# Deeper software pipeline in the per-tile loop: a longer lag for the weighted-sum matmuls, reordered vector steps, and the tile-finishing tasks moved to later slots with uniform task counting

A Trainium2 kernel in raw Bass, reviewed for correctness before it was run.

## The reference

~~~python
import numpy as np
import jax
import jax.numpy as jnp
def _softmax(x, axis=-1):
    return jax.nn.softmax(x, axis=axis)
def _gelu(x):
    return jax.nn.gelu(x, approximate=True)
def _silu(x):
    return jax.nn.silu(x)
def _sigmoid(x):
    return jax.nn.sigmoid(x)
def _layernorm(x, axis=-1, eps=1e-05):
    m = jnp.mean(x, axis=axis, keepdims=True)
    v = jnp.var(x, axis=axis, keepdims=True)
    return (x - m) / jnp.sqrt(v + eps)
def _scatter_add(tgt, idx, src, axis=0):
    return tgt.at[idx].add(src)
def _segment_sum(src, seg, n):
    return jax.ops.segment_sum(src, seg, n)
kernel_name = 'mk_rec_standalone_d1_rec_r8_b88c2e'
def setup_inputs(seed: int=0):
    np.random.seed(seed)
    _w = jnp.asarray
    def _rec_inputs():
        import jax
        import jax.numpy as jnp
        _rk = jax.random.key(seed)
        r_user = jax.random.randint(jax.random.fold_in(_rk, 1), (2048, 1), 16, 49993, jnp.int32)
        r_item = jnp.stack([jax.random.randint(jax.random.fold_in(jax.random.fold_in(_rk, 2), 0), (2048,), 1, 1000, jnp.int32), jax.random.randint(jax.random.fold_in(jax.random.fold_in(_rk, 2), 1), (2048,), 1, 1000, jnp.int32), jax.random.randint(jax.random.fold_in(jax.random.fold_in(_rk, 2), 2), (2048,), 0, 1000, jnp.int32)], axis=1)
        r_rec_his = jax.random.randint(jax.random.fold_in(_rk, 3), (2048, 200, 3), 0, 1000, jnp.int32)
        return (r_user, r_item, r_rec_his)
    r_user, r_item, r_rec_his = _rec_inputs()
    def _L0_rec_setup():
        import jax, jax.numpy as jnp
        import numpy as np
        B, L = (256, 200)
        D_FEAT = 32
        E = 3 * D_FEAT
        U = 64
        HID_ATT = 36
        H1, H2 = (200, 80)
        V_USER, V_ITEM = (6250, 1000)
        EPS = 1e-08
        def _dice(x, alpha, gamma, beta):
            mean = jnp.mean(x, axis=0, keepdims=True)
            var = jnp.var(x, axis=0, ddof=1, keepdims=True)
            xn = (x - mean) / jnp.sqrt(var + EPS) * gamma + beta
            p = jax.nn.sigmoid(xn)
            return alpha * (1.0 - p) * xn + p * xn
        key = jax.random.key(seed)
        ks = jax.random.split(key, 24)
        f = jax.random.normal
        inp = {'user': jax.random.randint(ks[0], (B, 1), 0, V_USER), 'item': jax.random.randint(ks[1], (B, 3), 0, V_ITEM), 'rec_his': jax.random.randint(ks[2], (B, L, 3), 0, V_ITEM), 'table_user': f(ks[3], (V_USER, U), dtype=jnp.float32) * 0.05, 'table_i1': f(ks[4], (V_ITEM, D_FEAT), dtype=jnp.float32) * 0.05, 'table_i2': f(ks[5], (V_ITEM, D_FEAT), dtype=jnp.float32) * 0.05, 'table_i3': f(ks[6], (V_ITEM, D_FEAT), dtype=jnp.float32) * 0.05, 'w_att1': f(ks[7], (HID_ATT, 4 * E), dtype=jnp.float32) * 0.05, 'b_att1': jnp.zeros((HID_ATT,), jnp.float32), 'w_att2': f(ks[8], (1, HID_ATT), dtype=jnp.float32) * 0.05, 'b_att2': jnp.zeros((1,), jnp.float32), 'w1': f(ks[9], (H1, 2 * E + U), dtype=jnp.float32) * 0.05, 'b1': jnp.zeros((H1,), jnp.float32), 'a1': f(ks[10], (H1,), dtype=jnp.float32) * 0.05, 'g1': jnp.ones((H1,), jnp.float32), 'be1': jnp.zeros((H1,), jnp.float32), 'w2': f(ks[11], (H2, H1), dtype=jnp.float32) * 0.05, 'b2': jnp.zeros((H2,), jnp.float32), 'a2': f(ks[12], (H2,), dtype=jnp.float32) * 0.05, 'g2': jnp.ones((H2,), jnp.float32), 'be2': jnp.zeros((H2,), jnp.float32), 'w3': f(ks[13], (1, H2), dtype=jnp.float32) * 0.05, 'b3': jnp.zeros((1,), jnp.float32)}
        return inp
    _L0_rec_all = _L0_rec_setup()
    _L0_rec_in = {k: v for k, v in _L0_rec_all.items() if k in ('table_user', 'table_i1', 'table_i2', 'table_i3', 'w_att1', 'b_att1', 'w_att2', 'b_att2', 'w1', 'b1', 'a1', 'g1', 'be1', 'w2', 'b2', 'a2', 'g2', 'be2', 'w3', 'b3')}
    del _L0_rec_all
    return {'r_user': r_user, 'r_item': r_item, 'r_rec_his': r_rec_his, 'L0_rec_table_user': _L0_rec_in['table_user'], 'L0_rec_table_i1': _L0_rec_in['table_i1'], 'L0_rec_table_i2': _L0_rec_in['table_i2'], 'L0_rec_table_i3': _L0_rec_in['table_i3'], 'L0_rec_w_att1': _L0_rec_in['w_att1'], 'L0_rec_b_att1': _L0_rec_in['b_att1'], 'L0_rec_w_att2': _L0_rec_in['w_att2'], 'L0_rec_b_att2': _L0_rec_in['b_att2'], 'L0_rec_w1': _L0_rec_in['w1'], 'L0_rec_b1': _L0_rec_in['b1'], 'L0_rec_a1': _L0_rec_in['a1'], 'L0_rec_g1': _L0_rec_in['g1'], 'L0_rec_be1': _L0_rec_in['be1'], 'L0_rec_w2': _L0_rec_in['w2'], 'L0_rec_b2': _L0_rec_in['b2'], 'L0_rec_a2': _L0_rec_in['a2'], 'L0_rec_g2': _L0_rec_in['g2'], 'L0_rec_be2': _L0_rec_in['be2'], 'L0_rec_w3': _L0_rec_in['w3'], 'L0_rec_b3': _L0_rec_in['b3']}
def reference(r_user, r_item, r_rec_his, L0_rec_table_user, L0_rec_table_i1, L0_rec_table_i2, L0_rec_table_i3, L0_rec_w_att1, L0_rec_b_att1, L0_rec_w_att2, L0_rec_b_att2, L0_rec_w1, L0_rec_b1, L0_rec_a1, L0_rec_g1, L0_rec_be1, L0_rec_w2, L0_rec_b2, L0_rec_a2, L0_rec_g2, L0_rec_be2, L0_rec_w3, L0_rec_b3):
    import jax
    import jax.numpy as jnp
    def _L0_rec_ref(user, item, rec_his, table_user, table_i1, table_i2, table_i3, w_att1, b_att1, w_att2, b_att2, w1, b1, a1, g1, be1, w2, b2, a2, g2, be2, w3, b3):
        import jax, jax.numpy as jnp
        import numpy as np
        B, L = (256, 200)
        D_FEAT = 32
        E = 3 * D_FEAT
        U = 64
        HID_ATT = 36
        H1, H2 = (200, 80)
        V_USER, V_ITEM = (6250, 1000)
        EPS = 1e-08
        def _dice(x, alpha, gamma, beta):
            mean = jnp.mean(x, axis=0, keepdims=True)
            var = jnp.var(x, axis=0, ddof=1, keepdims=True)
            xn = (x - mean) / jnp.sqrt(var + EPS) * gamma + beta
            p = jax.nn.sigmoid(xn)
            return alpha * (1.0 - p) * xn + p * xn
        user_emb = table_user[user[:, 0]]
        item_emb = jnp.concatenate([table_i1[item[:, 0]], table_i2[item[:, 1]], table_i3[item[:, 2]]], axis=1)
        ub = jnp.concatenate([table_i1[rec_his[:, :, 0]], table_i2[rec_his[:, :, 1]], table_i3[rec_his[:, :, 2]]], axis=2)
        mask = rec_his[:, :, 0] == 0
        q = jnp.broadcast_to(item_emb[:, None, :], ub.shape)
        att_in = jnp.concatenate([q, ub, q - ub, q * ub], axis=-1)
        h = att_in @ w_att1.T + b_att1
        score = (h @ w_att2.T + b_att2)[..., 0]
        score = jnp.where(mask, 0.0, score)
        browse = jnp.einsum('bl,ble->be', score, ub)
        feat = jnp.concatenate([item_emb, browse, user_emb], axis=-1)
        x = _dice(feat @ w1.T + b1, a1, g1, be1)
        x = _dice(x @ w2.T + b2, a2, g2, be2)
        x = jax.nn.sigmoid(x @ w3.T + b3)
        return x[:, 0]
    y = _L0_rec_ref(r_user, r_item, r_rec_his, L0_rec_table_user, L0_rec_table_i1, L0_rec_table_i2, L0_rec_table_i3, L0_rec_w_att1, L0_rec_b_att1, L0_rec_w_att2, L0_rec_b_att2, L0_rec_w1, L0_rec_b1, L0_rec_a1, L0_rec_g1, L0_rec_be1, L0_rec_w2, L0_rec_b2, L0_rec_a2, L0_rec_g2, L0_rec_be2, L0_rec_w3, L0_rec_b3)
    return y
_drawn_inputs = setup_inputs
def setup_inputs(seed=0):
    import zlib
    import numpy as np
    out = dict(_drawn_inputs(seed))
    spreads = {'L0_rec_b_att1': (0.0, 0.322),
     'L0_rec_b1': (0.0, 0.8),
     'L0_rec_g1': (1.0, 0.2),
     'L0_rec_be1': (0.0, 0.751),
     'L0_rec_b2': (0.0, 0.8),
     'L0_rec_g2': (1.0, 0.6),
     'L0_rec_be2': (0.0, 0.787)}
    factors = {'L0_rec_a1': 7.103, 'L0_rec_a2': 8.0}
    for name, (base, spread) in spreads.items():
        noise = np.random.default_rng([zlib.crc32(name.encode()), seed]).standard_normal(out[name].shape)
        drawn = base * np.exp(spread * noise) if base else spread * noise
        out[name] = jnp.asarray(drawn.astype(out[name].dtype))
    for name, factor in factors.items():
        out[name] = (out[name] * factor).astype(out[name].dtype)
    return out
~~~

## The kernel before

This version passed the check below.

Parts that the change does not touch are left out, as marked.

~~~python
from contextlib import ExitStack
import concourse.bass as bass
from concourse import mybir
F32 = mybir.dt.float32
BF16 = mybir.dt.bfloat16
I32 = mybir.dt.int32
U32 = mybir.dt.uint32
ALU = mybir.AluOpType
ACT = mybir.ActivationFunctionType
AX = mybir.AxisListType
FEAT = (1, 2, 0)
def build(nc, r_user, r_item, r_his, table_user, table_i1, table_i2, table_i3, w_att1, b_att1,
          w_att2, b_att2, w1, b1, a1, g1, be1, w2, b2, a2, g2, be2, w3, b3, out):
    B, HIST, NF = r_his.shape
    V, D = table_i1.shape
    VU, DU = table_user.shape
    HID = w_att1.shape[0]
    H1, H2 = w1.shape[0], w2.shape[0]
    tables = (table_i1, table_i2, table_i3)
    E = NF * D
    EPS = 1e-8
    ROUND = 1.5 * 2.0 ** 23
    POS = HIST // 2
    HI, LO = 40, 25
    MID = LO // 2
    FAR = 2.0 ** 100
    HB = HI + 2
    HJ, U = NF * HB, NF * LO
    TILE, HALF = 128, 64
    TILES = B // TILE
    STEPS = 16
    SLOTS = 32
    QUADS = HALF // 2
    MH = H1 // 2
    ROUNDS = ((0, 7), (7, 13), (13, 19), (19, 25))
    assert HI * LO == V and HJ <= 126 and STEPS * 8 == TILE and 2 * POS == HIST
    with ExitStack() as ctx:
        def sb(name, shape, dt=F32):
            return ctx.enter_context(nc.sbuf_tensor(name, shape, dt))
        def pb(name, shape, dt=F32):
            return ctx.enter_context(nc.psum_tensor(name, shape, dt))
        def sem(name):
            return ctx.enter_context(nc.semaphore(name))
# ... lines 44 to 73 left out
        tableT = sb("tableT", [E + 1, LO, HJ])
        item_ids = sb("item_ids", [TILE, TILES, NF], I32)
        user_ids = sb("user_ids", [TILE, TILES], I32)
        ids_f = sb("ids_f", [TILE, TILES])
        ids_raw = sb("ids_raw", [TILE, TILES])
        ids_neg = sb("ids_neg", [TILE, TILES])
        ids_u = sb("ids_u", [TILE, TILES, NF + 1], U32)
        ids_now = sb("ids_now", [TILE, NF + 1], U32)
        item_rows = sb("item_rows", [TILE, NF, D])
# ... lines 83 to 91 left out
        browseT = sb("browseT", [E, TILE])
        userT = sb("userT", [DU, TILE])
        weights_flat = weightsum[:, :, :, :].rearrange("p w l b -> p (w l b)")
        w1_rows = weights_flat[0:MH, 0:2 * (2 * E + DU)].rearrange("p (m k) -> p m k", m=2)
# ... lines 96 to 157 left out
        weightsum_in = sem("weightsum_in")
        misc_full = sem("misc_full")
        misc_copied = sem("misc_copied")
        dve_tail = sem("dve_tail")
        dve_tail_pre = sem("dve_tail_pre")
        root_ready = sem("root_ready")
        y_ready = sem("y_ready")
        gate_ready = sem("gate_ready")
        head_full = sem("head_full")
        head_copied = sem("head_copied")
        pool_passed = sem("pool_passed")
        pe_passed = sem("pe_passed")
        sp_passed = sem("sp_passed")
        item_kept = sem("item_kept")
        out_done = sem("out_done")
        def hi_rows(s4):
            return onehot_hi[:, s4, 0:4 * HJ * 4].rearrange("p (g v c) -> p g v c", v=HB, c=4)
        prologue = (["attw"] + [("tableT", i) for i in range(7)] + ["w1T", "w1uT", "w2T"]
                    + [("digit", 0, 0), ("digit", 1, 0), "item", "query"] + [("scoretab", r, 0) for r in range(4)])
        DIGITS0 = prologue.index(("digit", 1, 0)) + 1
        ITEM0 = prologue.index("item") + 1
        FIN = ["userT", "finish", "layer1"]
        in_slot = {0: ("scoretab", 0, 1), 1: ("scoretab", 1, 1), 2: ("scoretab", 2, 1), 3: ("scoretab", 3, 1),
                   4: "userT", 5: "finish", 6: "layer1", 7: ("digit", 0, 1), 8: ("digit", 1, 1),
                   16: "item", 17: "query", 18: ("scoretab", 0, 0), 19: ("scoretab", 1, 0), 20: ("scoretab", 2, 0), 21: ("scoretab", 3, 0),
                   23: ("digit", 0, 0), 24: ("digit", 1, 0)}
        order = sorted(in_slot)
        PER_TILE = len(order)
        def misc_before(t, slot):
            k = order.index(slot)
            if isinstance(t, int) and t == 0 and slot < 4:
                return len(prologue) + k
            return t * PER_TILE + (len(prologue) - len(FIN) + k)
        N_SMALL = 2 * NF + 1 + 3 + 8
        FIRST = 7
        SC_LAG = 3
        ctx.enter_context(nc.allow_non_contiguous_dma(reason="a few hundred weights and ids, loaded once"))
        block = ctx.enter_context(nc.Block())
        @block.sync
        def _(sp):
            def await_ge(signal, value):
                sp.wait_ge(signal, value)
                if not isinstance(value, int):
                    sp.sem_inc(sp_passed, 1)
            his_rows = r_his.rearrange("b l f -> b (l f)")
            sp.dma_start(raw[:, :], his_rows[0:HALF, :]).then_inc(raw_in, 16)
            sp.dma_start(item_ids[:, :, :], r_item.rearrange("(t p) f -> p t f", p=TILE)).then_inc(item_ids_in, 16)
            wsrc = w_att1.rearrange("h (a f e) -> h a f e", a=4, f=NF)
            for j in range(NF):
                sp.dma_start(wa[:, :, j, :], wsrc[:, :, FEAT[j], :]).then_inc(weights_in, 16)
            sp.wait_ge(attw_ready, 1)
            sp.dma_start(w2col[0:HID, E:E + 1], w_att2.rearrange("o h -> h o")).then_inc(weights_in, 16)
            sp.dma_start(wd[0:HID, E:E + 1], b_att1.rearrange("(h o) -> h o", o=1)).then_inc(weights_in, 16)
# ... lines 211 to 224 left out
            def place_scores(t, hb):
                g = 2 * t + hb
                await_ge(scores_split, 4 * g + 4)
                if isinstance(g, int) and g < 2:
                    sp.wait_ge(scoretab_zero, hb + 1)
                else:
                    await_ge(sel_full, 16 * g - 16)
                for j in range(NF):
                    r = slice(j * HB, j * HB + HI)
                    sp.dma_start(scoretab[r, hb, :, :, j * LO:(j + 1) * LO, :].rearrange("p q k l b -> p (q k) (l b)"),
                                 scores_b[r, :, :, :, :].rearrange("p q k l b -> p (q k) (l b)")
                                 ).then_inc(scoretab_in, 16)
            def collect_sums(t, w):
                k = 4 * t + w
                await_ge(wsum_copied, 8 * k + 8)
                if not (isinstance(k, int) and k < 1):
                    await_ge(weightsum_in, NF * 16 * k)
                if w == 0 and not (isinstance(t, int) and t == 0):
                    await_ge(misc_full, misc_before(t, 5) + 1)
                for j in range(NF):
                    r = slice(j * HB, (j + 1) * HB)
                    sp.dma_start(weightsum[r, w, :, :].rearrange("p l b -> p (l b)"),
                                 wsum_ring[r, w % 2, j * LO:(j + 1) * LO, :].rearrange("p l b -> p (l b)")
                                 ).then_inc(weightsum_in, 16)
            def tile(t, last=False):
                load_rows(2 * t + 1)
                if not (isinstance(t, int) and t == 0):
                    collect_sums(t - 1, 3)
                place_scores(t, 1)
                collect_sums(t, 0)
                if not last:
                    load_rows(2 * t + 2)
                collect_sums(t, 1)
                if not last:
                    place_scores(t + 1, 0)
                collect_sums(t, 2)
            place_scores(0, 0)
            tile(0)
            with sp.Fori(1, TILES - 1) as t:
                tile(t)
            tile(TILES - 1, last=True)
            collect_sums(TILES - 1, 3)
            sp.wait_ge(head_copied, 8)
            sp.dma_start(out.rearrange("(o b) -> o b", o=1), probs).then_inc(out_done, 16)
            sp.wait_ge(out_done, 16)
        @block.gpsimd
        def _(pool):
            n_step = [0]
            def await_ge(signal, value):
                pool.wait_ge(signal, value)
                if not isinstance(value, int):
                    pool.sem_inc(pool_passed, 1)
            def chain(ins):
                n_step[0] += 1
# ... lines 279 to 300 left out
            def gather_items(t):
                pool.tensor_copy(ids_now[:, 0:NF], ids_u[:, bass.ds(t, 1), 0:NF].rearrange("p o f -> p (o f)")
                                 ).then_inc(ids_ready, 1)
                await_ge(ids_ready, 1 if isinstance(t, int) else 2 * t)
                for j in range(NF):
                    pool.indirect_dma_start(out=item_rows[:, j, :], out_offset=None, in_=tables[FEAT[j]],
                                            in_offset=bass.IndirectOffsetOnAxis(ap=ids_now[:, j:j + 1], axis=0)
                                            ).then_inc(item_rows_in, 16)
            def gather_users(t):
                pool.tensor_copy(ids_now[:, NF:NF + 1], ids_u[:, bass.ds(t, 1), NF:NF + 1].rearrange("p o f -> p (o f)")
                                 ).then_inc(ids_ready, 1)
                await_ge(ids_ready, 2 * TILES if isinstance(t, int) else 2 * t + 3)
                pool.indirect_dma_start(out=user_rows[:, :], out_offset=None, in_=table_user,
                                        in_offset=bass.IndirectOffsetOnAxis(ap=ids_now[:, NF:NF + 1], axis=0)
                                        ).then_inc(user_rows_in, 16)
            def split(t, n):
                k = t * STEPS + n
                hb, q0, p2 = n // 8, (n % 8) * 4, n % 2
                if n in (0, 8):
# ... lines 320 to 339 left out
            def split_scores(copied, g, r):
                k = 4 * g + r
                lo = slice(*ROUNDS[r])
                full, part = scores_f[:, :, lo, :], [scores_b[:, :, i, lo, :] for i in range(3)]
                await_ge(misc_copied, copied)
                pool.tensor_tensor(part[1], full, part[0], ALU.subtract).then_inc(scores_step, 1)
                await_ge(scores_step, 2 * k + 1)
                pool.tensor_tensor(full, full, part[0], ALU.subtract).then_inc(scores_step, 1)
                await_ge(scores_step, 2 * k + 2)
                pool.tensor_tensor(part[2], full, part[1], ALU.subtract).then_inc(scores_split, 1)
            def step(t, n, last=False):
                split(t, n)
                if n in (1, 2, 3, 4):
                    split_scores(misc_before(t, n - 1) + 1, 2 * t + 1, n - 1)
                if n in (10, 11, 12, 13) and not last:
                    split_scores(misc_before(t, n + 8) + 1, 2 * t + 2, n - 10)
                if n == 0:
                    await_ge(misc_full, digit_read(t, 0))
                    make_digits(2 * t + 1)
                if n == 3 and not last:
                    await_ge(misc_full, item_read(t))
                    gather_items(t + 1)
                if n == 4:
                    if not (isinstance(t, int) and t == 0):
                        await_ge(misc_full, misc_before(t, 4) + 1)
                    gather_users(t)
                if n == 5:
                    await_ge(misc_copied, misc_before(t, 8) + 1)
                    make_keep(2 * t + 1, 1)
                if n == 8 and not last:
                    await_ge(misc_full, misc_before(t, 8) + 1)
                    make_digits(2 * t + 2)
                if n == 13 and not last:
                    await_ge(misc_copied, misc_before(t, 24) + 1)
                    make_keep(2 * t + 2, 0)
            def digit_read(t, _):
                return DIGITS0 if isinstance(t, int) and t == 0 else misc_before(t - 1, 24) + 1
            def item_read(t):
                return ITEM0 if isinstance(t, int) and t == 0 else misc_before(t - 1, 16) + 1
            chain(pool.memset(identf[:, :], 0.0))
            chain(pool.affine_select(out=identf[:, :], in_=identf[:, :], compare_op=ALU.not_equal, fill=1.0,
                                     base=0, pattern=[[-1, 128]], channel_multiplier=1))
            pool.tensor_copy(identb[:, :], identf[:, :]).then_inc(const_ready, 1)
            chain(pool.iota(iota_i[:, :, :], pattern=[[1, HI], [0, 4]], base=0, channel_multiplier=0))
            chain(pool.tensor_copy(iota_hi[:, :, :], iota_i[:, :, :]))
            chain(pool.iota(iota_i[:, 0:LO, :], pattern=[[1, LO], [0, 4]], base=-MID, channel_multiplier=0))
            chain(pool.tensor_copy(iota_lo[:, :, :], iota_i[:, 0:LO, :]))
            column = iota_lo[0:HI, :, 0]
            chain(pool.tensor_tensor(far_rows[:, 0, :], column, column, ALU.mult))
            pool.tensor_scalar(far_rows[:, 0, :], far_rows[:, 0, :], -FAR, None, ALU.mult).then_inc(far_made, 1)
            pool.tensor_scalar(far_rows[:, 1, :], column, 2.0 * FAR, None, ALU.mult).then_inc(far_made, 1)
            pool.sem_inc(const_ready, 1)
            await_ge(item_ids_in, 16)
            for c in range(NF + 1):
                rows = V if c < NF else VU
                src = item_ids[:, :, FEAT[c]] if c < NF else user_ids[:, :]
                if c == NF:
                    await_ge(user_ids_in, 16)
# ... lines 398 to 402 left out
            gather_items(0)
            await_ge(misc_copied, DIGITS0)
            make_keep(0, 0)
            for r in range(4):
                split_scores(len(prologue) - 3 + r, 0, r)
            for n in range(2):
                step(0, n)
            with pool.Fori(0, TILES - 1) as t:
                for n in range(2, STEPS + 2):
                    step(t + n // STEPS, n % STEPS)
            for n in range(2, STEPS):
                step(TILES - 1, n, last=True)
        @block.tensor
        def _(pe):
            def await_ge(signal, value):
                pe.wait_ge(signal, value)
                if not isinstance(value, int):
                    pe.sem_inc(pe_passed, 1)
            def hi_columns(s4, q, c):
                return onehot_hi[:, s4, q * HJ * 4 + c:q * HJ * 4 + c + 127 * 4 + 1:4]
            def transpose_hi(t, s):
                k = t * SLOTS + s
                pe.wait_ge(hi_ready, t * STEPS + s // 2 + 1)
                pe.wait_ge(lo_rows_ready, t * STEPS + s // 2 + 1)
                if not (isinstance(k, int) and k < 2):
                    pe.wait_ge(hiT_copied, k - 1)
# ... lines 429 to 449 left out
            def add_scores(t, s):
                k = t * SLOTS + s
                n = s // 2
                pe.wait_ge(scaled_ready, t * STEPS + n + 1)
                if not (isinstance(k, int) and k < 1):
                    pe.wait_ge(wsum_copied, k)
# ... lines 456 to 462 left out
            def task(what, seq, t):
                if not (isinstance(seq, int) and seq < 1):
                    await_ge(misc_copied, seq)
                name = what if isinstance(what, str) else what[0]
                if name == "attw":
                    await_ge(attw_ready, 3)
# ... lines 469 to 490 left out
                elif name == "w2T":
                    for m in range(2):
                        mm = pe.transpose(misc[0:MH, m * H2:(m + 1) * H2], w2_rows[:, m * MH:(m + 1) * MH],
                                          identf[0:H2, 0:H2])
                elif name == "digit":
                    hb, kind = what[2], what[1]
                    await_ge(digits_b_ready, (t * 2 + hb) * 2 + 2)
                    src = digits_b[:, kind, :].rearrange("p (c l f) -> p f c l", c=2, f=NF)
                    for j in range(NF):
                        for c in range(2):
# ... lines 501 to 511 left out
                elif name == "scoretab":
                    r, hb = what[1], what[2]
                    for i, lo in enumerate(range(*ROUNDS[r])):
                        mm = pe.matmul(misc[0:HJ, i * HALF:(i + 1) * HALF], tableT[:, lo, :],
                                       queryT[:, hb * HALF:(hb + 1) * HALF], start=True, stop=True)
                elif name == "finish":
                    await_ge(weightsum_in, (t + 1) * (4 * NF * 16))
                    for lo in range(LO):
                        mm = pe.matmul(misc[0:E, 0:TILE].rearrange("p (w b) -> p w b", w=4),
                                       table_blk[:, lo, :, :].rearrange("p j e -> p (j e)"),
                                       weightsum[0:HJ, :, lo, :], start=(lo == 0), stop=(lo == LO - 1))
                elif name == "userT":
                    await_ge(user_rows_in, (t + 1) * 16)
                    mm = pe.transpose(misc[0:DU, 0:TILE], user_rows[:, :], identf[:, :])
                elif name == "layer1":
                    items = item_now[0:E, :] if isinstance(t, int) and t == TILES - 1 else item_last[:, :]
                    for m in range(2):
                        o = misc[0:MH, m * TILE:(m + 1) * TILE]
                        pe.matmul(o, w1T[:, 0, m, :], items, start=True, stop=False)
                        pe.matmul(o, w1T[:, 1, m, :], browseT[:, :], start=False, stop=False)
                        mm = pe.matmul(o, w1T[0:DU, 2, m, :], userT[:, :], start=False, stop=True)
                mm.then_inc(misc_full, 1)
            def slot(t, s, last=False):
                if s < SLOTS - 1:
                    transpose_hi(t, s + 1)
                elif not last:
                    transpose_hi(t + 1, 0)
                read_scores(t, s)
                if s in in_slot:
                    what = in_slot[s]
                    if what in FIN:
                        if not (isinstance(t, int) and t == 0):
                            task(what, misc_before(t, s), t - 1)
                    elif s < 16:
                        task(what, misc_before(t, s), t)
                    elif not last:
                        task(what, misc_before(t, s), t + 1)
                if s >= SC_LAG:
                    add_scores(t, s - SC_LAG)
                elif not (isinstance(t, int) and t == 0):
                    add_scores(t - 1, s - SC_LAG + SLOTS)
            pe.wait_ge(const_ready, 1)
            pe.wait_ge(far_in, 2 * NF * 16)
            for seq, what in enumerate(prologue):
                task(what, seq, 0)
            transpose_hi(0, 0)
            for s in range(FIRST):
                slot(0, s)
            with pe.Fori(0, TILES - 1) as t:
                for s in range(FIRST, SLOTS + FIRST):
                    slot(t + s // SLOTS, s % SLOTS)
            for s in range(FIRST, SLOTS):
                slot(TILES - 1, s, last=True)
            for s in range(SLOTS - SC_LAG, SLOTS):
                add_scores(TILES - 1, s)
            base = misc_before(TILES - 1, 8) + 1
            for i, what in enumerate(FIN):
                task(what, base + i, TILES - 1)
            for q in range(4):
                pe.wait_ge(y_ready, 2 * q + 2)
                for m in range(2):
                    mm = pe.matmul(sel[0:H2, q, :], w2T[:, m, :], norm1[:, m, q * 512:(q + 1) * 512],
                                   start=(m == 0), stop=(m == 1))
                mm.then_inc(head_full, 1)
            for q in range(4):
                pe.wait_ge(y_ready, 8 + q + 1)
                pe.wait_ge(head_copied, 4)
                pe.matmul(sel[0:1, q, :], w3T[:, :], norm2[:, q * 512:(q + 1) * 512],
                          start=True, stop=True).then_inc(head_full, 1)
        @block.scalar
        def _(act):
            act.dma_start(user_ids[:, :], r_user.rearrange("(t p) o -> p (t o)", p=TILE)).then_inc(user_ids_in, 16)
            n_small = 0
# ... lines 585 to 618 left out
            def task(what, seq, t):
                act.wait_ge(misc_full, seq + 1)
                name = what if isinstance(what, str) else what[0]
                if name == "attw":
                    act.activation(vcol[:, :], misc[0:E, 0:2], ACT.Copy).then_inc(vcol_ready, 1)
# ... lines 624 to 634 left out
                elif name == "w2T":
                    ins = act.activation(w2T[:, :, :].rearrange("p m h -> p (m h)"), misc[0:MH, 0:2 * H2], ACT.Copy)
                elif name == "digit":
                    kind, hb = what[1], what[2]
                    for j in range(NF):
                        ins = act.activation(
                            digits[:, hb, kind, :, j, :].rearrange("p q (b c) -> p c q b", c=2),
                            misc_b[0:POS, 2 * j * HALF:(2 * j + 2) * HALF].rearrange("p (c q b) -> p c q b", c=2, b=2),
                            ACT.Copy)
                        if kind == 0:
                            ins = act.activation(
                                lo_terms[:, hb, :, j, 0, :].rearrange("p q (b c) -> p c q b", c=2),
# ... lines 647 to 655 left out
                elif name == "scoretab":
# ... lines 657 to 662 left out
                    ins = act.activation(scores_b[:, :, 0, l0:l1, :].rearrange("p q l b -> p l q b"), src, ACT.Copy)
                elif name == "finish":
                    ins = act.activation(browseT[:, :], misc[0:E, 0:TILE], ACT.Copy)
                elif name == "userT":
                    ins = act.activation(userT[:, :], misc[0:DU, 0:TILE], ACT.Copy)
                elif name == "layer1":
                    for m in range(2):
                        ins = act.activation(x1[:, m, bass.ds(t * TILE, TILE)], misc[0:MH, m * TILE:(m + 1) * TILE],
                                             ACT.Identity, bias=par1[:, 0, m:m + 1])
                ins.then_inc(misc_copied, 1)
            def lo_rows(t, n):
                k = t * STEPS + n
                hb, q0 = n // 8, (n % 8) * 4
                if n in (0, 8):
# ... lines 677 to 679 left out
                act.activation(hi_rows(n % 4)[:, :, HI:HB, :].rearrange("p g v c -> p g (v c)"),
                               lo_terms[:, hb, q0:q0 + 4, :, :, :].rearrange("p q j s c -> p (q j) (s c)"), ACT.Copy
                               ).then_inc(lo_rows_ready, 1)
            def slot(t, s, last=False):
                if s % 2 and s < SLOTS - 3:
                    lo_rows(t, s // 2 + 2)
                elif s % 2 and not last:
                    lo_rows(t + 1, s // 2 + 2 - STEPS)
                if s < SLOTS - 1:
                    copy_hiT(t, s + 1)
                elif not last:
                    copy_hiT(t + 1, 0)
                if s in in_slot:
                    what = in_slot[s]
                    if what in FIN:
                        if not (isinstance(t, int) and t == 0):
                            task(what, misc_before(t, s), t - 1)
                    elif s < 16:
                        task(what, misc_before(t, s), t)
                    elif not last:
                        task(what, misc_before(t, s), t + 1)
                if s >= SC_LAG:
                    copy_sums(t, s - SC_LAG)
                elif not (isinstance(t, int) and t == 0):
                    copy_sums(t - 1, s - SC_LAG + SLOTS)
            act.wait_ge(blk_zero, 2)
            for seq, what in enumerate(prologue):
                task(what, seq, 0)
            act.wait_ge(small_in, 16 * N_SMALL)
            lo_rows(0, 0)
            lo_rows(0, 1)
            copy_hiT(0, 0)
            for s in range(FIRST):
                slot(0, s)
            with act.Fori(0, TILES - 1) as t:
                for s in range(FIRST, SLOTS + FIRST):
                    slot(t + s // SLOTS, s % SLOTS)
            for s in range(FIRST, SLOTS):
                slot(TILES - 1, s, last=True)
            for s in range(SLOTS - SC_LAG, SLOTS):
                copy_sums(TILES - 1, s)
            base = misc_before(TILES - 1, 8) + 1
            for i, what in enumerate(FIN):
                task(what, base + i, TILES - 1)
            act.wait_ge(dve_tail, 1)
            act.activation(dice[0:MH, 0:2, 1], dice[0:MH, 0:2, 0], ACT.Sqrt).then_inc(root_ready, 1)
            act.wait_ge(dve_tail, 2)
            for q in range(4):
                for m in range(2):
                    c = slice(q * 512, (q + 1) * 512)
                    act.activation(gate1[:, m, c], x1[:, m, c], ACT.Sigmoid, bias=dice[0:MH, m, 4:5],
                                   scale=dice[0:MH, m, 3:4])
                    act.activation(norm1[:, m, c], x1[:, m, c], ACT.Identity, bias=dice[0:MH, m, 4:5],
                                   scale=dice[0:MH, m, 3:4]).then_inc(gate_ready, 1)
            for q in range(4):
                act.wait_ge(head_full, q + 1)
                act.activation(x2[:, q * 512:(q + 1) * 512], sel[0:H2, q, :], ACT.Identity,
                               bias=par2[:, 0:1]).then_inc(head_copied, 1)
            act.wait_ge(dve_tail, 3)
            act.activation(dice[0:H2, 2:3, 1], dice[0:H2, 2:3, 0], ACT.Sqrt).then_inc(root_ready, 1)
            act.wait_ge(dve_tail, 4)
            for q in range(4):
                c = slice(q * 512, (q + 1) * 512)
                act.activation(gate2[:, c], x2[:, c], ACT.Sigmoid, bias=dice[0:H2, 2, 4:5], scale=dice[0:H2, 2, 3:4])
                act.activation(norm2[:, c], x2[:, c], ACT.Identity, bias=dice[0:H2, 2, 4:5],
                               scale=dice[0:H2, 2, 3:4]).then_inc(gate_ready, 1)
            for q in range(4):
                act.wait_ge(head_full, 4 + q + 1)
# ... lines 748 to 750 left out
        def _(dve):
            def onehot(t, n, kind):
                k = t * STEPS + n
                hb, q0 = n // 8, (n % 8) * 4
                if n in (0, 8):
                    if isinstance(t, int) and t == 0 and n == 0:
                        dve.wait_ge(misc_copied, DIGITS0)
                    elif n == 0:
                        dve.wait_ge(misc_copied, misc_before(t - 1, 24) + 1)
                    else:
                        dve.wait_ge(misc_copied, misc_before(t, 8) + 1)
                src = digits[:, hb, kind, q0:q0 + 4, :, :]
                if kind == 1:
                    if not (isinstance(k, int) and k < 4):
                        dve.wait_ge(wsum_full, 2 * k - 6)
                    dve.tensor_tensor(hi_rows(n % 4)[:, :, 0:HI, :],
# ... lines 767 to 769 left out
                                      ALU.is_equal).then_inc(hi_ready, 1)
                else:
                    if not (isinstance(k, int) and k < 2):
                        dve.wait_ge(scaled_ready, k - 1)
# ... lines 774 to 778 left out
            def pick(t, s):
# ... lines 780 to 783 left out
                dve.tensor_reduce(score_j[:, n % 2, q0:q0 + 2, :, :].rearrange("p q c j -> p q (c j)"),
                                  sel[0:POS, 2 * (s % 2):2 * (s % 2) + 2, 0:4 * U].rearrange("p q (c v) -> p q c v", v=LO),
                                  AX.X, ALU.max).then_inc(score_ready, 1)
            def scale(t, n):
                k = t * STEPS + n
                dve.wait_ge(lo_ready, k + 1)
                dve.wait_ge(parts_ready, k + 1)
                if not (isinstance(k, int) and k < 2):
                    dve.wait_ge(wsum_full, 2 * k - 2)
                for i in range(3):
                    ins = dve.tensor_tensor(
                        scaled_lo[:, n % 2, :, i, :, :],
                        onehot_lo[:, n % 2, :, :, :, :].rearrange("p q j v c -> p q (j v) c"),
                        parts[:, n % 2, :, i, :].unsqueeze(2).to_broadcast([POS, 4, U, 4]), ALU.mult)
                ins.then_inc(scaled_ready, 1)
            def step(t, n, last=False):
                pick(t, 2 * n)
                pick(t, 2 * n + 1)
                for ahead, kind in ((2, 1), (1, 0)):
                    if n < STEPS - ahead:
                        onehot(t, n + ahead, kind)
                    elif not last:
                        onehot(t + 1, n + ahead - STEPS, kind)
                scale(t, n)
            dve.memset(w2col[:, :], 0.0).then_inc(dve_tail_pre, 1)
            dve.memset(wd[:, :], 0.0).then_inc(dve_tail_pre, 1)
            dve.wait_ge(dve_tail_pre, 2)
            dve.memset(w2col[:, E:E + 1], 1.0).then_inc(attw_ready, 1)
            dve.memset(table_blk[:, :, :, :], 0.0).then_inc(blk_zero, 1)
            dve.memset(far[:, :], 0.0).then_inc(far_zero, 1)
            dve.wait_ge(far_zero, 1)
            dve.memset(far_rows[:, 2, :], -FAR).then_inc(far_made, 1)
            dve.memset(hiT[:, :, 8 * POS:], 0.0).then_inc(dve_tail_pre, 1)
            dve.memset(onehot_hi[:, :, 4 * HJ * 4:], 0.0).then_inc(dve_tail_pre, 1)
            dve.memset(tableT[E:E + 1, :, :], 0.0).then_inc(dve_tail_pre, 1)
            dve.memset(item_now[E:E + 1, :], 1.0)
            dve.wait_ge(dve_tail_pre, 5)
            dve.memset(tableT[E:E + 1, :, (NF - 1) * HB:NF * HB], 1.0).then_inc(blk_zero, 1)
            dve.wait_ge(weights_in, (NF + 3) * 16)
            flat = [wa[:, a, :, :].rearrange("p j e -> p (j e)") for a in range(4)]
            dve.tensor_tensor(wd[0:HID, 0:E], flat[1], flat[2], ALU.subtract).then_inc(attw_ready, 1)
            dve.tensor_tensor(flat[0], flat[0], flat[2], ALU.add).then_inc(attw_ready, 1)
            dve.wait_ge(vcol_ready, 1)
            dve.wait_ge(const_ready, 1)
            dve.tensor_scalar(mapq[0:E, 0:E], identf[0:E, 0:E], vcol[:, 1:2], None, ALU.mult).then_inc(mapq_ready, 1)
            for hb in range(2):
                dve.memset(scoretab[:, hb, :, :, :, :].rearrange("p q k u b -> p (q k u b)").bitcast(F32), 0.0
                           ).then_inc(scoretab_zero, 1)
            dve.wait_ge(const_ready, 2)
            onehot(0, 0, 1)
            onehot(0, 1, 1)
            onehot(0, 0, 0)
            for n in range(2):
                step(0, n)
            with dve.Fori(0, TILES - 1) as t:
                for n in range(2, STEPS + 2):
                    step(t + n // STEPS, n % STEPS)
            for n in range(2, STEPS):
                step(TILES - 1, n, last=True)
            tail_n = [5]
            def chain(ins):
                tail_n[0] += 1
                ins.then_inc(dve_tail_pre, 1)
                dve.wait_ge(dve_tail_pre, tail_n[0])
            def moments(x, rows, m0, m1, stage):
                for m in range(m0, m1):
                    for q in range(4):
                        ins = dve.bn_stats(stats[0:rows, m, q, :], x(m)[:, q * 512:(q + 1) * 512])
                chain(ins)
                for m in range(m0, m1):
                    ins = dve.bn_aggr(mv[0:rows, m, :], stats[0:rows, m, :, :].rearrange("p q s -> p (q s)"))
                chain(ins)
                dve.tensor_scalar(dice[0:rows, m0:m1, 0], mv[0:rows, m0:m1, 1], float(B) / (B - 1), EPS,
                                  ALU.mult, ALU.add).then_inc(dve_tail, 1)
            def affine(rows, m0, m1, gamma, beta, alpha):
                d = dice[0:rows, m0:m1, :]
                dve.tensor_scalar(d[:, :, 5], alpha, -1.0, 1.0, ALU.mult, ALU.add)
                chain(dve.reciprocal(d[:, :, 2], d[:, :, 1]))
                chain(dve.tensor_tensor(d[:, :, 3], d[:, :, 2], gamma, ALU.mult))
                chain(dve.tensor_tensor(d[:, :, 6], mv[0:rows, m0:m1, 0], d[:, :, 3], ALU.mult))
                dve.tensor_tensor(d[:, :, 4], beta, d[:, :, 6], ALU.subtract).then_inc(dve_tail, 1)
            dve.wait_ge(misc_copied, misc_before(TILES - 1, 8) + 1 + len(FIN))
            moments(lambda m: x1[:, m, :], MH, 0, 2, 0)
            dve.wait_ge(root_ready, 1)
            affine(MH, 0, 2, par1[:, 2, :], par1[:, 3, :], par1[:, 1, :])
            for q in range(4):
                for m in range(2):
                    c = slice(q * 512, (q + 1) * 512)
                    dve.wait_ge(gate_ready, 2 * q + m + 1)
                    chain(dve.tensor_scalar(gate1[:, m, c], gate1[:, m, c], dice[0:MH, m, 5:6], par1[:, 1, m:m + 1],
                                            ALU.mult, ALU.add))
                    dve.tensor_tensor(norm1[:, m, c], norm1[:, m, c], gate1[:, m, c], ALU.mult).then_inc(y_ready, 1)
            dve.wait_ge(head_copied, 4)
            moments(lambda m: x2, H2, 2, 3, 1)
            dve.wait_ge(root_ready, 2)
            affine(H2, 2, 3, par2[:, 2:3], par2[:, 3:4], par2[:, 1:2])
            for q in range(4):
                c = slice(q * 512, (q + 1) * 512)
                dve.wait_ge(gate_ready, 8 + q + 1)
                chain(dve.tensor_scalar(gate2[:, c], gate2[:, c], dice[0:H2, 2, 5:6], par2[:, 1:2], ALU.mult, ALU.add))
                dve.tensor_tensor(norm2[:, c], norm2[:, c], gate2[:, c], ALU.mult).then_inc(y_ready, 1)
_INS = ['r_user', 'r_item', 'r_rec_his', 'L0_rec_table_user', 'L0_rec_table_i1', 'L0_rec_table_i2',
# ... lines 886 to 888 left out
def kernel(**inputs):
# ... lines 890 to 894 left out
    for name in _INS:
        a = np.ascontiguousarray(inputs[name])
        arrays[f"in_{name}_dram"] = a
        args.append(nc.dram_tensor(f"in_{name}_dram", a.shape, mybir.dt.from_np(a.dtype), kind="ExternalInput").ap())
    rows = inputs["r_user"].shape[0]
    out = nc.dram_tensor("out_0_dram", (rows,), F32, kind="ExternalOutput").ap()
    build(nc, *args, out)
    r = run_bass_kernel_spmd(nc, [arrays], core_ids=[0])
    return r.results[0]["out_0_dram"]
~~~

## The change

The change gives the score-weighted sums more slack. `scale` for a step now runs one vector step later, and `add_scores` and `copy_sums` trail the score reads by five slots instead of three, so the vector engine need not wait at once for the parts that GpSimd splits. Because the last sums of a tile now arrive later, `userT`, `finish` and `layer1` move to slots 10 to 12 of the next tile, with the gates on SP and GpSimd moved to match. Tile 0 gets placeholder increments in those slots, so `misc_before` becomes a single linear formula.

~~~diff
--- before.py
+++ after.py
@@ -177,21 +177,18 @@
         DIGITS0 = prologue.index(("digit", 1, 0)) + 1
         ITEM0 = prologue.index("item") + 1
         FIN = ["userT", "finish", "layer1"]
         in_slot = {0: ("scoretab", 0, 1), 1: ("scoretab", 1, 1), 2: ("scoretab", 2, 1), 3: ("scoretab", 3, 1),
-                   4: "userT", 5: "finish", 6: "layer1", 7: ("digit", 0, 1), 8: ("digit", 1, 1),
+                   7: ("digit", 0, 1), 8: ("digit", 1, 1), 10: "userT", 11: "finish", 12: "layer1",
                    16: "item", 17: "query", 18: ("scoretab", 0, 0), 19: ("scoretab", 1, 0), 20: ("scoretab", 2, 0), 21: ("scoretab", 3, 0),
                    23: ("digit", 0, 0), 24: ("digit", 1, 0)}
         order = sorted(in_slot)
         PER_TILE = len(order)
         def misc_before(t, slot):
-            k = order.index(slot)
-            if isinstance(t, int) and t == 0 and slot < 4:
-                return len(prologue) + k
-            return t * PER_TILE + (len(prologue) - len(FIN) + k)
+            return t * PER_TILE + (len(prologue) + order.index(slot))
         N_SMALL = 2 * NF + 1 + 3 + 8
-        FIRST = 7
-        SC_LAG = 3
+        FIRST = 13
+        SC_LAG = 5
         ctx.enter_context(nc.allow_non_contiguous_dma(reason="a few hundred weights and ids, loaded once"))
         block = ctx.enter_context(nc.Block())
         @block.sync
         def _(sp):
@@ -239,9 +236,9 @@
                 await_ge(wsum_copied, 8 * k + 8)
                 if not (isinstance(k, int) and k < 1):
                     await_ge(weightsum_in, NF * 16 * k)
                 if w == 0 and not (isinstance(t, int) and t == 0):
-                    await_ge(misc_full, misc_before(t, 5) + 1)
+                    await_ge(misc_full, misc_before(t, 11) + 1)
                 for j in range(NF):
                     r = slice(j * HB, (j + 1) * HB)
                     sp.dma_start(weightsum[r, w, :, :].rearrange("p l b -> p (l b)"),
                                  wsum_ring[r, w % 2, j * LO:(j + 1) * LO, :].rearrange("p l b -> p (l b)")
@@ -358,15 +355,15 @@
                     make_digits(2 * t + 1)
                 if n == 3 and not last:
                     await_ge(misc_full, item_read(t))
                     gather_items(t + 1)
-                if n == 4:
-                    if not (isinstance(t, int) and t == 0):
-                        await_ge(misc_full, misc_before(t, 4) + 1)
-                    gather_users(t)
                 if n == 5:
                     await_ge(misc_copied, misc_before(t, 8) + 1)
                     make_keep(2 * t + 1, 1)
+                if n == 7:
+                    if not (isinstance(t, int) and t == 0):
+                        await_ge(misc_full, misc_before(t, 10) + 1)
+                    gather_users(t)
                 if n == 8 and not last:
                     await_ge(misc_full, misc_before(t, 8) + 1)
                     make_digits(2 * t + 2)
                 if n == 13 and not last:
@@ -541,8 +538,11 @@
                     what = in_slot[s]
                     if what in FIN:
                         if not (isinstance(t, int) and t == 0):
                             task(what, misc_before(t, s), t - 1)
+                        else:
+                            pe.wait_ge(misc_full, misc_before(t, s))
+                            pe.sem_inc(misc_full, 1)
                     elif s < 16:
                         task(what, misc_before(t, s), t)
                     elif not last:
                         task(what, misc_before(t, s), t + 1)
@@ -563,9 +563,9 @@
             for s in range(FIRST, SLOTS):
                 slot(TILES - 1, s, last=True)
             for s in range(SLOTS - SC_LAG, SLOTS):
                 add_scores(TILES - 1, s)
-            base = misc_before(TILES - 1, 8) + 1
+            base = misc_before(TILES - 1, 12) + 1
             for i, what in enumerate(FIN):
                 task(what, base + i, TILES - 1)
             for q in range(4):
                 pe.wait_ge(y_ready, 2 * q + 2)
@@ -693,8 +693,11 @@
                     what = in_slot[s]
                     if what in FIN:
                         if not (isinstance(t, int) and t == 0):
                             task(what, misc_before(t, s), t - 1)
+                        else:
+                            act.wait_ge(misc_copied, misc_before(t, s))
+                            act.sem_inc(misc_copied, 1)
                     elif s < 16:
                         task(what, misc_before(t, s), t)
                     elif not last:
                         task(what, misc_before(t, s), t + 1)
@@ -717,9 +720,9 @@
             for s in range(FIRST, SLOTS):
                 slot(TILES - 1, s, last=True)
             for s in range(SLOTS - SC_LAG, SLOTS):
                 copy_sums(TILES - 1, s)
-            base = misc_before(TILES - 1, 8) + 1
+            base = misc_before(TILES - 1, 12) + 1
             for i, what in enumerate(FIN):
                 task(what, base + i, TILES - 1)
             act.wait_ge(dve_tail, 1)
             act.activation(dice[0:MH, 0:2, 1], dice[0:MH, 0:2, 0], ACT.Sqrt).then_inc(root_ready, 1)
@@ -798,14 +801,17 @@
                 ins.then_inc(scaled_ready, 1)
             def step(t, n, last=False):
                 pick(t, 2 * n)
                 pick(t, 2 * n + 1)
-                for ahead, kind in ((2, 1), (1, 0)):
-                    if n < STEPS - ahead:
-                        onehot(t, n + ahead, kind)
-                    elif not last:
-                        onehot(t + 1, n + ahead - STEPS, kind)
-                scale(t, n)
+                if n < STEPS - 2:
+                    onehot(t, n + 2, 1)
+                elif not last:
+                    onehot(t + 1, n + 2 - STEPS, 1)
+                if n > 0:
+                    scale(t, n - 1)
+                elif not (isinstance(t, int) and t == 0):
+                    scale(t - 1, STEPS - 1)
+                onehot(t, n, 0)
             dve.memset(w2col[:, :], 0.0).then_inc(dve_tail_pre, 1)
             dve.memset(wd[:, :], 0.0).then_inc(dve_tail_pre, 1)
             dve.wait_ge(dve_tail_pre, 2)
             dve.memset(w2col[:, E:E + 1], 1.0).then_inc(attw_ready, 1)
@@ -831,16 +837,16 @@
                            ).then_inc(scoretab_zero, 1)
             dve.wait_ge(const_ready, 2)
             onehot(0, 0, 1)
             onehot(0, 1, 1)
-            onehot(0, 0, 0)
-            for n in range(2):
+            for n in range(3):
                 step(0, n)
             with dve.Fori(0, TILES - 1) as t:
-                for n in range(2, STEPS + 2):
+                for n in range(3, STEPS + 3):
                     step(t + n // STEPS, n % STEPS)
-            for n in range(2, STEPS):
+            for n in range(3, STEPS):
                 step(TILES - 1, n, last=True)
+            scale(TILES - 1, STEPS - 1)
             tail_n = [5]
             def chain(ins):
                 tail_n[0] += 1
                 ins.then_inc(dve_tail_pre, 1)
@@ -861,9 +867,9 @@
                 chain(dve.reciprocal(d[:, :, 2], d[:, :, 1]))
                 chain(dve.tensor_tensor(d[:, :, 3], d[:, :, 2], gamma, ALU.mult))
                 chain(dve.tensor_tensor(d[:, :, 6], mv[0:rows, m0:m1, 0], d[:, :, 3], ALU.mult))
                 dve.tensor_tensor(d[:, :, 4], beta, d[:, :, 6], ALU.subtract).then_inc(dve_tail, 1)
-            dve.wait_ge(misc_copied, misc_before(TILES - 1, 8) + 1 + len(FIN))
+            dve.wait_ge(misc_copied, misc_before(TILES - 1, 12) + 1 + len(FIN))
             moments(lambda m: x1[:, m, :], MH, 0, 2, 0)
             dve.wait_ge(root_ready, 1)
             affine(MH, 0, 2, par1[:, 2, :], par1[:, 3, :], par1[:, 1, :])
             for q in range(4):
~~~

## The check

The check is the build for the chip, then a run in the instruction-level simulator with its race detector on. The run must end, and the outputs must be finite and agree with the reference within bounds. The ways it can end:

A. it passes
B. a data race: two accesses to the same memory (SBUF, PSUM or DRAM) that nothing orders, a PSUM bank conflict among them
C. a semaphore race: a wait that different increments can meet, or an increment or clear that is not ordered with a wait and can change what the wait sees
D. deadlock or hang: instructions wait on each other for ever, whether the build finds the cycle, the simulator stops, or the run times out
E. NaN or inf turns up in an output or on the way
F. wrong values: finite, but they differ from the reference by more than the check allows
G. a read of memory that was never written or still holds another tile's data, or an access out of bounds
H. the build refuses the kernel: no space, an operand or instruction that the hardware rules do not allow, or a check of the builder such as low-precision accumulation
I. the chip stops the program with an error

## The review, before the run

**Misc counts.** The prologue has 19 tasks and `PER_TILE` is 17. Slots 7 and 8 of tile 0 take sequences 23 and 24. The placeholders lift `misc_full` and `misc_copied` from 25 to 28, each incremented by its usual engine after a wait on its own count. `item` at slot 16 is sequence 28, so this agrees. `FIRST = 13` keeps all placeholders in static code. The tail base `misc_before(TILES - 1, 12) + 1` is right, because slots from 16 on are skipped in the last tile.

**GpSimd.** `gather_users` at n == 7 waits for `misc_before(t, 10) + 1`, which is 26 for t = 0, and the placeholder supplies it. `ids_ready` keeps its order: 1, then 2t+2 for items and 2t+3 for users, ending at 32.

**SP.** `collect_sums(t-1, 3)` needs `copy_sums(t-1, 31)`, now at ACT slot 4 of tile t, before `finish` at slot 11. `collect_sums(t, 0)` waits for `finish`. Both are satisfiable.

**Vector engine.** `onehot(n, 0)` waits for scale n-2, and scale n-1 is issued just before it. `scale(n-1)` waits for `wsum_full` 2n-4. `onehot(n+2, 1)` waits for `wsum_full` 2n-2, that is `add_scores(2n-3)`, now at PE slot 2n+2. That slot needs only `pick(2n)`, one-hot n+1 and scale n-2, all issued earlier. There is no cycle on this engine alone. The reuse of `digits` stays ordered through `copy_sums`.

**`onehot_hi` and ACT: least trusted.** The buffer has four versions (`n % 4`). Two engines fill it: DVE writes rows 0:HI, and ACT writes rows HI:HB in `lo_rows`. PE reads all HB rows, since the sums collected in `wsum_ring` span `j * HB:(j + 1) * HB`. Writing step k therefore requires the sums of step k-4, which is `wsum_full >= 2k-6`. DVE states exactly that wait.

The body of `lo_rows` is partly left out. It computes `k = t * STEPS + n`, which no visible line uses, so a guard on k almost surely stands there.

ACT calls `lo_rows(t, s // 2 + 2)` as the first thing in an odd slot, before `copy_hiT(t, s + 1)`. At slot 2m+1 it writes step m+2 and needs `wsum_full >= 2m-2`, which is `add_scores(2m-3)`.
- With lag 3 this ran at PE slot 2m, already past.
- With lag 5 it runs at PE slot 2m+2. There `read_scores(t, s)` comes first and needs `copy_hiT(2m+2)`, which ACT issues after the blocked `lo_rows`.

With numbers, tile 0:
- ACT slot 5 starts `lo_rows(0, 4)` and waits for `wsum_full >= 2`.
- PE slot 5 finishes `add_scores(0, 0)`, so `wsum_full` is 1.
- PE slot 6 issues `transpose_hi(0, 7)`, then stops in `read_scores(0, 6)` for `copy_hiT(0, 6)`.
- `add_scores(0, 1)`, which would bring `wsum_full` to 2, stands behind it in the same in-order stream.
- ACT cannot reach `copy_hiT(0, 6)`, and DVE waits in `onehot(0, 4, 1)` for the same `wsum_full` value.

ACT and PE wait on each other for ever. A guard through `hi_ready` would close the same circle, because DVE's one-hot 4 waits for `wsum_full >= 2` too.

If `lo_rows` has no guard and leaned on ACT's earlier `copy_sums`, lag 3 ordered it exactly: `copy_sums(2m-3)` at slot 2m. Lag 5 orders only up to 2m-6 before slot 2m+1's own copy, so the write would race PE's read. In every reading, four versions are too few for this lag while ACT runs two steps ahead and `lo_rows` stands before `copy_hiT` in its slot. A lag of 4 would still fit: `add_scores(2m-3)` at slot 2m+1 follows `read_scores(2m+1)`, whose copy is made at ACT slot 2m.

**Other.** Shapes, dtypes, PSUM layout and arithmetic are untouched.

Chances: A 5%, B 8%, C 2%, D 81%, E 1%, F 1%, G 1%, H 1%, I 0%.

Forecast: D.

## The result

The version deadlocked.

~~~text
DeadlockException: Deadlock detected!
simulate(): machine quiescent with 7 timeline(s) still parked — deadlock:
  core 0 I-1865: parked on SemWait { wait: SyncWait { sync_type: semaphore, id: 122, ant_name: Some("hiT_copied"), wait_mode: sem_ge_imm, wait_value: Some(7), wait_reg: None }, receive_overhead_ns: 12 }
  core 0 I-500: parked on SemWait { wait: SyncWait { sync_type: semaphore, id: 129, ant_name: Some("score_ready"), wait_mode: sem_ge_reg, wait_value: None, wait_reg: Some("Pool_tmp_497") }, receive_overhead_ns: 8 }
  core 0 I-6638: parked on SemWait { wait: SyncWait { sync_type: semaphore, id: 133, ant_name: Some("wsum_full"), wait_mode: sem_ge_imm, wait_value: Some(2), wait_reg: None }, receive_overhead_ns: 8 }
  core 0 I-6640: parked on DeviceAcquire { device: Engine { engine: Activation, component: WAIT_STAGE }, role: OTHER, parts: DeviceParts { mask: 65535, mode: 0 } }
  core 0 I-7456: parked on SemWait { wait: SyncWait { sync_type: semaphore, id: 133, ant_name: Some("wsum_full"), wait_mode: sem_ge_imm, wait_value: Some(2), wait_reg: None }, receive_overhead_ns: 7 }
  core 0 I-7458: parked on DeviceAcquire { device: Engine { engine: DVE, component: WAIT_STAGE }, role: OTHER, parts: DeviceParts { mask: 65535, mode: 0 } }
  core 0 I-80: parked on SemWait { wait: SyncWait { sync_type: semaphore, id: 136, ant_name: Some("scores_split"), wait_mode: sem_ge_imm, wait_value: Some(8), wait_reg: None }, receive_overhead_ns: 0 }
  Core 0: PE waits for ACT, ACT waits for PE.
  The program has branches, so an instruction said to be still to come may never run.
  Core 0: PE is stuck at I-1865 (EventSemaphore, just before kernel.py:442): hiT_copied (Sem122) is 6 and must be >= 7. ACT I-6641 (Activation, kernel.py:609) would add 1, but comes 2 instructions after I-6638, where ACT is stuck; 57 more instructions would add to it.
  Core 0: ACT is stuck at I-6638 (Activation, kernel.py:680): wsum_full (Sem133) is 1 and must be >= 2. PE I-1923 (Matmult, kernel.py:457) would add 1, but comes 57 instructions after I-1865, where PE is stuck; 62 more instructions would add to it.
  Core 0: DVE is stuck at I-7456 (TensorTensor, kernel.py:769): wsum_full (Sem133) is 1 and must be >= 2. PE I-1923 (Matmult, kernel.py:457) would add 1, but comes 57 instructions after I-1865, where PE is stuck; 62 more instructions would add to it.
[cut]
~~~

## The repair

A later version passed the same check. Against the failing version:

~~~diff
--- before.py
+++ after.py
@@ -675,22 +675,18 @@
                 hb, q0 = n // 8, (n % 8) * 4
                 if n in (0, 8):
                     act.wait_ge(lo_terms_ready, 2 * t + hb + 1)
                 if not (isinstance(k, int) and k < 4):
                     act.wait_ge(wsum_full, 2 * k - 6)
                 act.activation(hi_rows(n % 4)[:, :, HI:HB, :].rearrange("p g v c -> p g (v c)"),
                                lo_terms[:, hb, q0:q0 + 4, :, :, :].rearrange("p q j s c -> p (q j) (s c)"), ACT.Copy
                                ).then_inc(lo_rows_ready, 1)
             def slot(t, s, last=False):
-                if s % 2 and s < SLOTS - 3:
-                    lo_rows(t, s // 2 + 2)
-                elif s % 2 and not last:
-                    lo_rows(t + 1, s // 2 + 2 - STEPS)
                 if s < SLOTS - 1:
                     copy_hiT(t, s + 1)
                 elif not last:
                     copy_hiT(t + 1, 0)
                 if s in in_slot:
                     what = in_slot[s]
                     if what in FIN:
                         if not (isinstance(t, int) and t == 0):
                             task(what, misc_before(t, s), t - 1)
@@ -699,24 +695,27 @@
                             act.sem_inc(misc_copied, 1)
                     elif s < 16:
                         task(what, misc_before(t, s), t)
                     elif not last:
                         task(what, misc_before(t, s), t + 1)
                 if s >= SC_LAG:
                     copy_sums(t, s - SC_LAG)
                 elif not (isinstance(t, int) and t == 0):
                     copy_sums(t - 1, s - SC_LAG + SLOTS)
+                if s % 2 == 0 and s < SLOTS - 2:
+                    lo_rows(t, s // 2 + 1)
+                elif s % 2 == 0 and not last:
+                    lo_rows(t + 1, 0)
             act.wait_ge(blk_zero, 2)
             for seq, what in enumerate(prologue):
                 task(what, seq, 0)
             act.wait_ge(small_in, 16 * N_SMALL)
             lo_rows(0, 0)
-            lo_rows(0, 1)
             copy_hiT(0, 0)
             for s in range(FIRST):
                 slot(0, s)
             with act.Fori(0, TILES - 1) as t:
                 for s in range(FIRST, SLOTS + FIRST):
                     slot(t + s // SLOTS, s % SLOTS)
             for s in range(FIRST, SLOTS):
                 slot(TILES - 1, s, last=True)
             for s in range(SLOTS - SC_LAG, SLOTS):
~~~

## Which parts matter

Each of these was run through the same check:

- only the part of the repair at lines 684 to 687 (from `if s % 2 and s < SLOTS - 3:`) of the failing version: deadlocked, as before
- only the part of the repair at lines 708 to 708 (from `act.wait_ge(blk_zero, 2)`) of the failing version: failed with a data race ("RaceCondition: Single-core race (core 0) / WRITE(onehot_hi) without proper synchronization with prior op READ(onehot_hi) which is PE instruction #131, but this WRITE is only synchronized with PE instructions through #130. / Prior Instruction I-1586 :  PE Matmult wait:S[hiT_copied]>=1 out=[dt.bfloat16@hiT_ps_set:[[2048, 128], [1, 100]]] in=[dt.bfloat16@identb_set:[[128, 100], [1, 100]], dt.bfloat16@onehot_hi_set+2024:[[8096, 100], [4, 128]]] start_tensor_calc=True stop_tensor_calc=True is_transpose=True tile_size=(128, 128) tile_position=(0, 0) ")
- only the part of the repair at lines 713 to 713 (from `lo_rows(0, 1)`) of the failing version: produced NaN or inf ("NonfiniteError: hiT_ps has 4800 nan elements, 4.6875%")
- the repair without its part at lines 684 to 687 (from `if s % 2 and s < SLOTS - 3:`) of the failing version: failed with a data race ("RaceCondition: Single-core race (core 0) / WRITE(onehot_hi) without proper synchronization with prior op READ(onehot_hi) which is PE instruction #223, but this WRITE is only synchronized with PE instructions through #222. / Prior Instruction I-1689 :  PE Matmult wait:S[hiT_copied]>=3 out=[dt.bfloat16@hiT_ps_set:[[2048, 128], [1, 100]]] in=[dt.bfloat16@identb_set:[[128, 100], [1, 100]], dt.bfloat16@onehot_hi_set+4048:[[8096, 100], [4, 128]]] start_tensor_calc=True stop_tensor_calc=True is_transpose=True tile_size=(128, 128) tile_position=(0, 0) ")
- the repair without its part at lines 708 to 708 (from `act.wait_ge(blk_zero, 2)`) of the failing version: deadlocked, as before
- the repair without its part at lines 713 to 713 (from `lo_rows(0, 1)`) of the failing version: failed with a data race ("RaceCondition: Single-core race (core 0) / WRITE(onehot_hi) without proper synchronization with prior op READ(onehot_hi) which is PE instruction #131, but this WRITE is only synchronized with PE instructions through #130. / Prior Instruction I-1586 :  PE Matmult wait:S[hiT_copied]>=1 out=[dt.bfloat16@hiT_ps_set:[[2048, 128], [1, 100]]] in=[dt.bfloat16@identb_set:[[128, 100], [1, 100]], dt.bfloat16@onehot_hi_set+2024:[[8096, 100], [4, 128]]] start_tensor_calc=True stop_tensor_calc=True is_transpose=True tile_size=(128, 128) tile_position=(0, 0) ")

## Why

**The fault.** Two lines together close the cycle: `SC_LAG = 5`, and the old first statement of the ACT slot, `if s % 2 and s < SLOTS - 3:` / `lo_rows(t, s // 2 + 2)`. The repair prints the guard inside `lo_rows`: `act.wait_ge(wsum_full, 2 * k - 6)` for k of 4 or more.

**General count.** At ACT slot 2m+1, `lo_rows` writes step m+2 and needs `wsum_full` >= 2m-2. The last increment it needs comes from `add_scores(2m-3)`, which PE issues at slot 2m-3+SC_LAG.
- With lag 3 that is slot 2m. The read in that slot needs `copy_hiT(2m)`, and ACT has issued that at slot 2m-1.
- With lag 5 it is slot 2m+2. `read_scores` comes before `add_scores` in that slot and needs `copy_hiT(2m+2)`, which ACT issues in slot 2m+1 behind `lo_rows`.

**Order of events, tile 0.** The first guarded call is k = 4, at ACT slot 5.
- On ACT, `lo_rows(0, 4)` (I-6638, line 680, needs `wsum_full` 2) stands before the activation that raises `hiT_copied` to 7 (I-6641), which is `copy_hiT(0, 6)`.
- On PE, the wait for `hiT_copied` >= 7 (I-1865) stands before the matmul of `add_scores(0, 1)` (I-1923, line 457).
- `add_scores(0, 0)` ran at slot 5, so `wsum_full` is 1 and PE is in slot 6. `transpose_hi(0, 7)` asks only for 6, so the wait for 7 belongs to `read_scores(0, 6)`, whose body is left out.

PE therefore waits for ACT and ACT for PE. DVE, stopped on the same `wsum_full` value with k = 4 in `onehot`, is a victim. GpSimd and SP are also parked but form no part of the cycle the tool names.

**The repair.** It moves the call to the end of even slots, as `lo_rows(t, s // 2 + 1)`. At slot 2m it needs `wsum_full` >= 2m-4, that is `add_scores(2m-5)`, at PE slot 2m. That slot's read needs `copy_hiT(2m)`, made at ACT slot 2m-1. ACT now runs one step ahead instead of two, behind the copies PE needs. The guard and the four versions remain, so this is a cure. The lag of 5 and all other parts of the change stayed and passed.

**The three parts are one move.**
- The deletion alone, or the repair without the insertion, deadlocks. By count those leave `lo_rows` running only for the first one or two steps, so PE would starve for `lo_rows_ready`. That count points to a different hang; its message is not printed.
- The insertion alone, or the repair without dropping `lo_rows(0, 1)`, writes step 1 twice. The detector reports the write against a PE transpose at offset 2024, version 1, waiting for `hiT_copied` >= 1, which is `transpose_hi(0, 2)`.
- The repair with the old calls kept writes step 2 twice, and the race is at offset 4048, version 2.
- Dropping only `lo_rows(0, 1)` leaves rows HI:HB of version 1 unwritten. That is 2 rows for each of 3 features, 6 of 128, exactly the 4.6875% of NaN in `hiT_ps`.

**Unrelated.** The `misc_before` formula, the placeholder increments, the moved FIN tasks, `FIRST = 13` and the DVE reordering were untouched by the repair.

**Not settled.** Whether a lag of 4 with the old ACT order, or more versions of `onehot_hi`, would also pass was not run.

## On a chip

It would hang on a chip too, since each engine's in-order stream holds the increment the other waits for. The Trainium skill's "Debugging Trainium Hangs" lists an unsatisfiable set of semaphore waits as a cause of kernel hangs, and its "TensorE: Matmul & The Clock Gate" says matmuls stay in program order, so PE would not pull `add_scores(0, 1)` ahead. No chip run is shown.

## The review in hindsight

The review was right on letter and mechanism. The deciding step was to turn `lo_rows(t, s // 2 + 2)` into the demand `wsum_full >= 2m-2`, convert that through `SC_LAG` into PE slot 2m+2, and then ask what PE needs earlier in that slot. Its tile 0 numbers match the tool: `wsum_full` at 1, PE stopped before `add_scores(0, 1)`, ACT in `lo_rows(0, 4)`, DVE held on the same value.

The guard was in lines left out. The review inferred it from the otherwise unused `k = t * STEPS + n` and from the matching DVE wait, and it also worked out the cases with another guard or none. In the case with none it is one off: the last copy before ACT slot 2m+1 is `copy_sums(2m-5)`, not 2m-6, which is still short of the 2m-3 needed. The repair prints the guard as inferred.

Its diagnosis that four versions are too few "while ACT runs two steps ahead" and `lo_rows` stands before `copy_hiT` fits the repair, which keeps four versions, brings ACT to one step ahead and moves the call behind the copies PE needs. Its remark that a lag of 4 would fit was not run. No real flaw shows in the other sections: the counts they checked were left as they were by the passing version.

## What to carry to other kernels

When the lag of a consumer grows, list every engine that waits for that consumer before reusing a ring buffer, and recompute in which slot the awaited increment now comes. Then check what the consumer's engine must pass before it in that slot: if the waiting engine supplies it later in its own stream, the two deadlock. A producer that fills only part of a shared buffer has the same reuse distance as the main one when the same reader takes both parts. When such a call is moved, its prelude and loop copies must move together, as the partial repairs here raced, read unwritten rows or hung.
